# A change to a kernel

A Trainium2 kernel in raw Bass. Each change is traced through the code before it is run; then its result is given, and at the end why.

## The inputs

From the reference program:

~~~python
kernel_name = 'mk_vit_tower_d2_tok_img256_r4_a0c09e'
~~~

The reference program's inputs, by name, type and shape:

~~~text
x: float32 [8, 3, 128, 128]
L0_tok_Wp: float32 [768, 64]
L0_tok_bp: float32 [64]
L0_tok_W1: float32 [2, 64]
L0_tok_b1: float32 [64]
L0_tok_W2: float32 [64, 64]
L0_tok_b2: float32 [64]
L0_attn_Wq: float32 [512, 64]
L0_attn_Wk: float32 [64, 64]
L0_attn_Wv: float32 [64, 64]
L0_attn_Wo: float32 [64, 512]
L0_ffn_attention_mask: float32 [8, 1, 1, 1024]
L0_ffn_wr: float32 [64, 1]
L0_ffn_br: float32 [1]
L0_ffn_w1: float32 [64, 256]
L0_ffn_b1: float32 [256]
L0_ffn_w2: float32 [256, 64]
L0_ffn_b2: float32 [64]
L1_attn_edge_index: int32 [2, 16384]
L1_attn_edge_attr: float32 [16384, 3]
L1_attn_Wq: float32 [64, 64]
L1_attn_bq: float32 [64]
L1_attn_Wk: float32 [64, 64]
L1_attn_bk: float32 [64]
L1_attn_Wv: float32 [64, 64]
L1_attn_bv: float32 [64]
L1_attn_Wo: float32 [64, 64]
L1_attn_bo: float32 [64]
L1_attn_We: float32 [3, 8]
L1_attn_be: float32 [8]
L1_ffn_router_w: float32 [8, 64]
L1_ffn_w1: float32 [8, 64, 64]
L1_ffn_b1: float32 [8, 64]
L1_ffn_w2: float32 [8, 64, 64]
L1_ffn_b2: float32 [8, 64]
~~~

## The kernel

This version passes the check below. Parts that the changes do not touch are left out, as marked.

~~~python
import numpy as np
import concourse.bass as bass
from concourse import mybir
from contextlib import ExitStack
P = 128
BATCH, CH, SIDE, PATCH = 8, 3, 128, 16
NP = SIDE // PATCH
TOK = NP * NP
D = 64
HEADS = 8
HD = D // HEADS
EXPERTS = 8
HID = 4 * D
KX = CH * PATCH * PATCH // P
SC0 = 1.0 / float(np.sqrt(np.float32(8)))
SC0_INV = float(np.nextafter(np.float32(1) / np.float32(SC0), np.float32(4)))
FIELDS = {
    "wp": [("Wp", P, KX * D)],
    "pos": [("posW2", D + 2, D), ("posW1", 3, D), ("grid", 3, P)],
    "ident": [("ident", P, P), ("col_idx", P, 1), ("row_pow", P, 2)],
    "attn0": [("Wq0", P, 4 * D), ("Wk0", P, D), ("WoT", P, 4 * D)],
    "both": [("WvT", D, 2 * D), ("w1f", D, HID), ("wr", D, 1), ("Wq1", D, 2 * P), ("Wk1", D, 2 * P), ("Wv1", D, D)],
# ... lines 23 to 30 left out
TWICE = ("both", "expert")
def width(group):
    return sum(n for _, _, n in FIELDS[group])
def vit_tower(nc, I, packs, out):
# ... lines 35 to 38 left out
    ALU = mybir.AluOpType
    ACT = mybir.ActivationFunctionType
    X = mybir.AxisListType.X
    NT = BATCH * TOK
    SLOTS = NT // P
    HALF = NT // 2
    EDGES = I["L1_attn_edge_index"].shape[1]
    ROWE = EDGES // P
    KSEL = max(1, TOK // 2) - 1
    EPS = 1e-5
    WARM = 12
    EXPO = 127
    ABSENT = D * EXPO
    ctx = ExitStack()
    with ctx:
        def sb(name, shape, dt=fp32):
            return ctx.enter_context(nc.sbuf_tensor(name, shape, dt))
        def sem(name):
            return ctx.enter_context(nc.semaphore(name))
        pack = {g: sb(f"pack_{g}", [P, width(g)]) for g in FIELDS}
        at = {}
# ... lines 60 to 72 left out
        eye2, earlier = at["eye2"], at["earlier"]
# ... lines 74 to 76 left out
        rwT, b2e, b1e = at["rwT"], at["b2e"], at["b1e"]
# ... lines 78 to 84 left out
        sel3 = sb("sel3", [3 * EXPERTS, 4, P], bf16)
        ident_h = sb("ident_h", [P, P], bf16)
# ... lines 87 to 91 left out
        G = sb("G", [P, HEADS, D])
# ... lines 93 to 114 left out
        rs = [sb(f"rs{i}", [P, HALF]) for i in range(4)]
        xC = [sb(f"xC{i}", [P, HALF]) for i in range(4)]
        xS = sb("xS", [P, HALF])
        resT = sb("resT", [P, HALF])
# ... lines 119 to 121 left out
        bo1c = sb("bo1c", [1, D])
        bo_col = sb("bo_col", [P, 2])
        wB = sb("wB", [P, 4, TOK])
        gateB = sb("gateB", [P, HALF])
        yG = sb("yG", [P, HALF])
        q0 = sb("q0", [P, 2, 4, HALF])
        v0 = sb("v0", [P, 2, HALF])
        M0 = sb("M0", [P, SLOTS, D])
        ahead_h = sb("ahead_h", [P, 4, TOK], bf16)
        h4 = sb("h4", [P, SLOTS, D])
        top0 = sb("top0", [P, 3, SLOTS, HEADS])
        shift = sb("shift", [P, HEADS])
        E0 = sb("E0", [P, SLOTS, HEADS, TOK])
        WoS = sb("WoS", [P, SLOTS, HEADS, D])
        hid = sb("hid", [P, 2, NT])
        wdiag = sb("wdiag", [P, 4, TOK])
        wcol = sb("wcol", [P, 4])
        gap = sb("gap", [P, 4, TOK])
        gate_bar = sb("gate_bar", [P, TOK])
        qT1 = sb("qT1", [P, 2, NT])
        kT1 = sb("kT1", [P, 2, NT])
        vB = sb("vB", [P, BATCH, 4, 2 * (HD + 1)])
        top1 = sb("top1", [P, SLOTS, HEADS])
        E1 = sb("E1", [P, SLOTS, HEADS, TOK])
        ET = sb("ET", [P, SLOTS, 4, P])
        rden = sb("rden", [P, SLOTS, HEADS])
        ctxn = sb("ctxn", [P, SLOTS, D])
        ctxT = sb("ctxT", [D, NT])
        lg = sb("lg", [P, SLOTS, EXPERTS])
        lgd = sb("lgd", [P, SLOTS, EXPERTS])
        lgt = sb("lgt", [P, SLOTS, EXPERTS])
        better = sb("better", [P, 2, SLOTS * EXPERTS, EXPERTS])
        erank = sb("erank", [P, SLOTS * EXPERTS])
        esel = sb("esel", [P, SLOTS, EXPERTS])
        esum = sb("esum", [P, SLOTS])
        mhalf = sb("mhalf", [P, SLOTS, EXPERTS])
        bar = sb("bar", [P, EXPERTS, EXPERTS])
        comb = sb("comb", [P, SLOTS, EXPERTS])
        combT = sb("combT", [EXPERTS, NT])
        part = sb("part", [P, SLOTS, EXPERTS])
        comb3 = sb("comb3", [P, SLOTS, 3, EXPERTS], bf16)
        comb3T = sb("comb3T", [3 * EXPERTS, NT], bf16)
        ge = sb("ge", [P, 4, NT])
        gs = sb("gs", [P, 4, NT])
        yT = sb("yT", [P, 2, P])
        psum = ctx.enter_context(nc.psum_tensor("psum", [P, 8, 512], fp32))
        B = [psum[:, i, :] for i in range(8)]
        in_ids, in_wp, in_pos, in_ident, in_attn0, in_both, in_mid, in_expert, in_moe = (
            sem(f"in_{n}") for n in ("ids", "wp", "pos", "ident", "attn0", "both", "mid", "expert", "moe"))
        in_x = [sem(f"in_x{i}") for i in range(3)]
        in_attr, out_done = sem("in_attr"), sem("out_done")
        s_warm, const_edge, const_l1, const_moe = (sem(n) for n in ("warm_ready", "const_edge", "const_l1", "const_moe"))
        s_blk, s_centre = sem("mean64_ready"), sem("centre_ready")
# ... lines 175 to 192 left out
        s_cmp, s_rank, s_gate, s_yg, s_res = (sem("ahead_ready"), sem("rank_ps"), sem("gate_ready"), sem("gated_ready"),
                                              sem("residual_ready"))
        s_h2, s_woc, s_boc, s_boc_ev = sem("h2_ready"), sem("wo1_centred"), sem("bias_col_ps"), sem("bias_col_ready")
        s_vec = sem("vector_step")
        s_q1, s_q1_ev, s_k1, s_k1_ev = sem("q1_ps"), sem("q1_ready"), sem("k1_ps"), sem("k1_ready")
        s_v1, s_v1_ev = sem("v1_ps"), sem("v1_ready")
        s_sc1, s_mx1, s_sub1, s_exp1 = sem("scores1_ps"), sem("max1_done"), sem("shifted1"), sem("exp1_done")
        s_q1_v = sem("q1_ready_dve")
        s_et, s_et_ev_a, s_et_ev_v, s_av = sem("ET_ps"), sem("ET_ready_act"), sem("ET_ready_dve"), sem("ctx_ps")
        s_ctx, s_ctxT, s_ctxT_ev, s_res3 = sem("ctx_ready"), sem("ctxT_ps"), sem("ctxT_ready"), sem("residual3_ready")
        s_lg, s_lgd, s_lgt, s_comb = sem("logits_ps"), sem("logit_gap"), sem("logit_tanh"), sem("comb_ready")
        s_eh, s_eg, s_cr, s_gs = sem("expert_hid_ps"), sem("expert_gelu"), sem("comb_rep_ps"), sem("expert_scaled")
        s_bar = sem("bar_ready")
        s_ct, s_ct_ev, s_fin, s_yT_v, s_yT_a, s_yR, s_out_v, s_out_a = sem("combT_ps"), sem("combT_ready"), sem("moe_ps"), sem("result_dve"), sem("result_act"), sem("result_rows_ps"), sem("out_dve"), sem("out_act")
        s_c3, s_c3_ev = sem("comb3T_ps"), sem("comb3T_ready")
        C3 = B[3][0:3 * EXPERTS, 0:NT // 2].bitcast(bf16)
        block = ctx.enter_context(nc.Block())
        def bc(ap, axis, n):
            u = ap.unsqueeze(axis)
            shape = list(u.shape)
            shape[axis] = n
            return u.broadcast_to(shape)
        @block.sync
        def _(sp):
            def load(dst, src, s):
                sp.dma_start(dst, src).then_inc(s, 16)
            load(pack["wp"][:, :], packs["wp"], in_wp)
            for i in range(3):
                load(Xt[:, :, 2 * i:2 * i + 2, :], packs["x"][:, :, 2 * i:2 * i + 2, :], in_x[i])
            load(pack["attn0"][:, :], packs["attn0"], in_attn0)
            for c in range(2):
                load(pack["both"][c * D:(c + 1) * D, :], packs["both"][0:D, :], in_both)
            load(pack["mid"][:, :], packs["mid"], in_mid)
            for c in range(2):
                load(pack["expert"][c * D:(c + 1) * D, :], packs["expert"][0:D, :], in_expert)
            load(pack["moe"][:, :], packs["moe"], in_moe)
            out_v = out.rearrange("(c s b) t d -> s (b t) c d", c=2, s=2)
            h4_v = h4[:, :, :].rearrange("p (c s) d -> p s c d", c=2)
            sp.wait_ge(s_out_a, 1)
            sp.dma_start(out_v[0], h4_v[:, 0, :, :]).then_inc(out_done, 16)
            sp.wait_ge(s_out_v, 1)
            sp.dma_start(out_v[1], h4_v[:, 1, :, :]).then_inc(out_done, 16)
            sp.wait_ge(out_done, 32)
        @block.gpsimd
        def _(pool):
            gp = nc.gpsimd
            gp.iota(iota16[:, :, :], [[1, 16], [0, P]], base=0, channel_multiplier=0,
                    allow_small_or_imprecise_dtypes=True).then_inc(const_edge, 1)
            gp.memset(mean64[:, :], 0.0).then_inc(s_blk, 1)
            pool.wait_ge(s_blk, 1)
            for c in range(2):
                half = slice(c * D, (c + 1) * D)
                gp.memset(mean64[half, half], 1.0 / D).then_inc(s_blk, 1)
                pool.wait_ge(s_blk, c + 2)
            gp.memset(eps[:, :], EPS).then_inc(s_blk, 1)
            pool.wait_ge(in_ident, 16)
            gp.tensor_copy(row_pow[:, :], row_pow_f).then_inc(const_edge, 1)
            gp.tensor_copy(ident_h[:, :], ident).then_inc(const_moe, 1)
            gp.memset(ones_h[:, :], 1.0).then_inc(const_l1, 1)
            gp.memset(biasP[:, :, :], 0.0).then_inc(const_l1, 1)
            gp.memset(attr[:, :], 1.0).then_inc(const_l1, 1)
            gp.memset(vB[:, :, :, :], 0.0).then_inc(const_l1, 1)
            pool.wait_ge(const_l1, 4)
            for u in range(2):
                gp.memset(vB[u * TOK:(u + 1) * TOK, :, :, u * (HD + 1) + HD:u * (HD + 1) + HD + 1], 1.0).then_inc(const_l1, 1)
                pool.wait_ge(const_l1, 5 + u)
            pool.wait_ge(s_wsum, 3)
            gp.tensor_scalar(wmean[:, 0:KX], wsum[:, 0:KX], 1.0 / D, None, ALU.mult).then_inc(s_wmean, 1)
            gp.tensor_scalar(wmean[0:D + 2, KX:KX + 1], wsum[0:D + 2, KX:KX + 1], 1.0 / D, None, ALU.mult).then_inc(s_wmean, 1)
            def scaled_Wo(s, u, ready):
                pool.wait_ge(s_rinv, ready)
                gp.tensor_tensor(WoS[:, s, 4 * u:4 * u + 4, :].rearrange("p (b n) d -> p b n d", b=2),
                                 bc(WoT[:, 2 * u:2 * u + 2, :], 1, 2),
                                 bc(top0[:, 2, s, 4 * u:4 * u + 4].rearrange("p (b n) -> p b n", b=2), 3, D),
                                 ALU.mult).then_inc(s_wos, 1)
            scaled_Wo(0, 0, 1)
            scaled_Wo(0, 1, 2)
            scaled_Wo(1, 0, 3)
            scaled_Wo(1, 1, 3)
            scaled_Wo(2, 0, 4)
            scaled_Wo(3, 1, 5)
            pool.wait_ge(s_edge, 1)
            gp.indirect_dma_start(out=attr[:, 0:3], out_offset=None, in_=I["L1_attn_edge_attr"],
                                  in_offset=bass.IndirectOffsetOnAxis(ap=edge_u[:, 0:1], axis=0)).then_inc(in_attr, 16)
            pool.wait_ge(in_mid, 16)
            gp.tensor_scalar(gate_bar[:, :], earlier, -2e-38, None, ALU.mult).then_inc(s_gbar, 1)
            pool.wait_ge(s_h, 2)
            pool.wait_ge(s_x, 2)
            gp.tensor_tensor(resT[:, :], hT[1][:, :], xC[1][:, :], ALU.add).then_inc(s_res, 1)
            pool.wait_ge(in_moe, 16)
            gp.tensor_copy(sel3[:, :, :].rearrange("k q m -> k (q m)"), at["sel3"]).then_inc(const_moe, 1)
            gp.tensor_scalar(bar[:, :, :], earlier8, -2e-38, None, ALU.mult).then_inc(s_bar, 1)
            pool.wait_ge(s_yg, 1)
            pool.wait_ge(s_res, 1)
            gp.tensor_tensor(hT[2][:, :], resT[:, :], yG[:, :], ALU.add).then_inc(s_h2, 1)
            pool.wait_ge(s_hm_ev, 1)
            pool.wait_ge(s_h2, 1)
            gp.tensor_tensor(hM[:, :], hT[2][:, :], meanT[:, :], ALU.add).then_inc(s_h2, 1)
            pool.wait_ge(s_x, 4)
            pool.wait_ge(s_h2, 2)
            gp.tensor_tensor(resT3[:, :], hM[:, :], xC[3][:, :], ALU.add).then_inc(s_res3, 1)
        @block.scalar
        def _(act):
            sc = nc.scalar
            act.dma_start(ids[:, :], I["L1_attn_edge_index"][1, :].rearrange("(p e) -> p e", p=P)).then_inc(in_ids, 16)
            act.dma_start(pack["pos"][0:D + 2, :], packs["pos"][0:D + 2, :]).then_inc(in_pos, 16)
            act.dma_start(pack["ident"][:, :], packs["ident"]).then_inc(in_ident, 16)
            sc.preload_act_table_set("natural_log_exp_and_others")
            def deviation(k):
                HC, V = ((B[1], B[2]), (B[7], B[0]), (B[0], B[1]), (B[6], B[1]))[k]
                act.wait_ge(s_hc, k + 1)
                if k == 3:
                    act.wait_ge(s_boc_ev, 1)
                    sc.activation(sq[k][:, :], HC[:, 0:HALF], ACT.Square, bias=bo_col[:, 1:2]).then_inc(s_sq, 1)
                else:
                    sc.activation(sq[k][:, :], HC[:, 0:HALF], ACT.Square).then_inc(s_sq, 1)
                if k == 0:
                    sc.activation(hT[0][:, :], HC[:, 0:HALF], ACT.Copy).then_inc(s_h, 1)
                act.wait_ge(s_blk, 4)
                act.wait_ge(s_var, k + 1)
                sc.activation(lv[k][:, :], V[:, 0:HALF], ACT.Ln, bias=eps[:, 0:1]).then_inc(s_lv, 1)
                act.wait_ge(s_lv, k + 1)
                sc.activation(rs[k][:, :], lv[k][:, :], ACT.Exp, scale=-0.5).then_inc(s_rs, 1)
            act.wait_ge(s_posh, 1)
            sc.activation(posh[0:D, :], B[4][0:D, 0:P], ACT.Relu).then_inc(s_posh_ev, 1)
            deviation(0)
            for u in range(2):
                act.wait_ge(s_q0, 2 * u + 1)
                sc.activation(q0[:, 0, 2 * u:2 * u + 2, :], B[4 + u][:, :].rearrange("p (q t) -> p q t", q=2),
                              ACT.Copy).then_inc(s_q0_a, 1)
            act.wait_ge(s_v0, 1)
            sc.activation(v0[:, :, :], psum[:, 2:4, 0:HALF], ACT.Copy).then_inc(s_v0_ev, 1)
            def mixed(s):
                act.wait_ge(s_m0, s + 1)
                sc.activation(M0[:, s, :], B[2 * s][:, 0:D], ACT.Copy).then_inc(s_m0_ev, 1)
            act.wait_ge(s_shift, 1)
            for u in range(2):
                for i in range(4 * u, 4 * u + 4):
                    ins = sc.activation(E0[:, 0, i, :], B[i // 4][:, i % 4 * TOK:(i % 4 + 1) * TOK], ACT.Exp,
                                        bias=shift[:, i:i + 1], scale=SC0)
                ins.then_inc(s_exp0h, 1)
            for s in range(1, SLOTS):
                act.wait_ge(s_sub0, s)
                sc.activation(E0[:, s, :, :].rearrange("p (m q) t -> p m (q t)", m=2), psum[:, 2 * s:2 * s + 2, 0:HALF],
                              ACT.Exp, scale=SC0).then_inc(s_exp0, 1)
            mixed(0)
            act.wait_ge(s_rinv, 4)
            for i in range(4, HEADS):
                ins = sc.activation(WoS[:, 2, i, :], WoT[:, 2 + i % 2, :], ACT.Copy, scale=top0[:, 2, 2, i:i + 1])
# ... lines 342 to 344 left out
            mixed(3)
            act.wait_ge(in_mid, 16)
            sc.activation(bq_scaled[:, :], bq1, ACT.Copy, scale=SC0).then_inc(s_bq, 1)
            deviation(1)
            sc.preload_act_table(ACT.Gelu_apprx_tanh)
            for k in range(2):
                act.wait_ge(s_hid, k + 1)
                sc.activation(hid[:, k, :].rearrange("p (c t) -> p c t", c=2), psum[:, 4 * k:4 * k + 2, 0:HALF],
                              ACT.Gelu_apprx_tanh, bias=b1f[:, k:k + 1]).then_inc(s_gelu, 1)
            sc.preload_act_table_set("natural_log_exp_and_others")
            deviation(2)
            act.wait_ge(s_hm, 1)
            sc.activation(meanT[:, :], B[3][:, 0:HALF], ACT.Copy).then_inc(s_hm_ev, 1)
            act.wait_ge(s_bq, 1)
            for c, g, ready in ((0, 0, 1), (1, 0, 4), (1, 1, 4)):
                act.wait_ge(s_q1, ready)
                sc.activation(qT1[:, g, c * HALF:(c + 1) * HALF], B[4 + 2 * c][:, g * HALF:(g + 1) * HALF],
                              ACT.Identity, bias=bq_scaled[:, g:g + 1], scale=SC0).then_inc(s_q1_ev, 1)
            def exp1(s):
                act.wait_ge(s_sub1, s + 1)
                sc.activation(E1[:, s, :, :], E1[:, s, :, :], ACT.Exp).then_inc(s_exp1, 1)
            def et_copy(s):
                act.wait_ge(s_et, s + 1)
                bank = B[2 + s % 2]
                sc.activation(ET[:, s, :, :].rearrange("p q n -> p (q n)"), bank[:, :], ACT.Copy).then_inc(s_et_ev_a, 1)
            exp1(0)
            exp1(1)
# ... lines 372 to 376 left out
            for c in range(2):
                act.wait_ge(s_ctxT, c + 1)
                bank = (B[7], B[0])[c]
                sc.activation(ctxT[:, c * HALF:(c + 1) * HALF], bank[0:D, 0:HALF], ACT.Copy).then_inc(s_ctxT_ev, 1)
            deviation(3)
            sc.preload_act_table(ACT.Gelu)
            act.wait_ge(in_moe, 16)
            for q in range(4):
                if q == 2:
                    act.wait_ge(s_lgd, 1)
                    sc.activation(lgt[:, :, :], lgd[:, :, :], ACT.Tanh, scale=0.5).then_inc(s_lgt, 1)
                act.wait_ge(s_eh, q // 2 + 1)
                first, at_ = 4 + q // 2 * 2, q % 2 * HALF
                sc.activation(ge[:, q, :].rearrange("p (c t) -> p c t", c=2), psum[:, first:first + 2, at_:at_ + HALF],
                              ACT.Gelu, bias=b1e[:, q:q + 1]).then_inc(s_eg, 1)
            act.wait_ge(s_ct, 1)
            sc.activation(combT[:, :], B[1][0:EXPERTS, :], ACT.Copy).then_inc(s_ct_ev, 1)
            act.wait_ge(s_fin, 1)
            sc.activation(yT[:, 0, :], B[4][:, 0:P], ACT.Identity, bias=bo_col[:, 0:1]).then_inc(s_yT_a, 1)
            act.wait_ge(s_yR, 1)
            sc.activation(h4[:, :, :].rearrange("p (c s) d -> p s c d", c=2)[:, 0, :, :],
                          B[6][:, 0:P].rearrange("p (c d) -> p c d", c=2), ACT.Copy).then_inc(s_out_a, 1)
        @block.vector
        def _(dve):
            ve = nc.vector
            step = [0]
            def link(ins):
                step[0] += 1
                ins.then_inc(s_vec, 1)
                dve.wait_ge(s_vec, step[0])
            ve.memset(warm[:, :], 0.0).then_inc(s_warm, 1)
            ve.memset(posh[D:D + 2, :], 1.0).then_inc(s_warm, 1)
            dve.wait_ge(in_ids, 16)
            link(ve.tensor_scalar(idf[:, 0, :], ids[:, :], 0.0, float(TOK), ALU.is_lt, ALU.mult))
            link(ve.tensor_tensor(idf[:, 1, :], ids[:, :], idf[:, 0, :], ALU.add))
            link(ve.tensor_scalar(idf[:, 2, :], idf[:, 1, :], float(TOK), -1.0, ALU.min, ALU.max))
            for k in range(4):
                ins = ve.tensor_scalar(idb[:, k, :], idf[:, 2, :], float(-16 * k), None, ALU.add)
            link(ins)
            dve.wait_ge(const_edge, 1)
            def hot(k):
                ve.tensor_tensor(onehot[:, 16 * k:16 * k + 16, :], bc(idb[:, k, :], 1, 16), iota16[:, :, :],
                                 ALU.is_equal).then_inc(s_hot, 1)
            def centred(dst, src, sums, n):
                ve.tensor_reduce(sums, src, X, ALU.add).then_inc(s_wsum, 1)
                dve.wait_ge(s_wsum, n)
                ve.scalar_tensor_tensor(dst, bc(sums, len(src.shape) - 1, D), -1.0 / D, src, ALU.mult, ALU.add).then_inc(s_wpc, 1)
# ... lines 424 to 435 left out
            def normal(k):
                HC = (B[1], B[7], B[0])[k]
                dve.wait_ge(s_hc, k + 1)
                dve.wait_ge(s_rs, k + 1)
                ve.tensor_tensor(xC[k][:, :], HC[:, 0:HALF], rs[k][:, :], ALU.mult).then_inc(s_x, 1)
            dve.wait_ge(s_g, 1)
            ve.tensor_copy(G[:, 0:HEADS:2, :], B[6][:, 0:256].rearrange("p (q c) -> p q c", c=D)).then_inc(s_g_ev, 1)
            ve.tensor_copy(G[:, 1:HEADS:2, :], B[5][:, 0:256].rearrange("p (q c) -> p q c", c=D)).then_inc(s_g_ev, 1)
            normal(0)
            for c in range(2):
                there, here = slice(c * D, (c + 1) * D), slice((1 - c) * D, (2 - c) * D)
                ve.tensor_tensor(xS[there, :], B[1][here, 0:HALF], rs[0][here, :], ALU.mult).then_inc(s_xs, 1)
            dve.wait_ge(s_expo, 4)
            ve.tensor_scalar(expo[:, :, :], B[0][:, 0:2 * TOK].bitcast(i32).rearrange("p (j u) -> p j u", u=2),
                             23, None, ALU.logical_shift_right).then_inc(s_expo_ev, 1)
            for u in range(2):
                dve.wait_ge(s_q0, 2 * u + 2)
                ve.tensor_copy(q0[:, 1, 2 * u:2 * u + 2, :], B[6 + u][:, :].rearrange("p (q t) -> p q t", q=2)).then_inc(s_q0_v, 1)
            def softmax0_max(s):
                S = psum[:, 2 * s:2 * s + 2, 0:HALF].rearrange("p m (q t) -> p m q t", t=TOK)
                dve.wait_ge(s_sc0, s + 1)
                ve.tensor_reduce(top0[:, 0, s, :].rearrange("p (m q) -> p m q", m=2), S, X, ALU.max,
                                 negate=True).then_inc(s_mx0, 1)
            def softmax0_sum(s, heads, done):
                ve.tensor_reduce(top0[:, 1, s, heads], E0[:, s, heads, :], X, ALU.add).then_inc(s_sum0, 1)
                dve.wait_ge(s_sum0, done)
                ve.reciprocal(top0[:, 2, s, heads], top0[:, 1, s, heads]).then_inc(s_rinv, 1)
            softmax0_max(0)
            dve.wait_ge(s_mx0, 1)
            ve.tensor_scalar(shift[:, :], top0[:, 0, 0, :], SC0, None, ALU.mult).then_inc(s_shift, 1)
            softmax0_max(1)
            softmax0_max(2)
# ... lines 468 to 503 left out
            dve.wait_ge(s_boc, 1)
            ve.tensor_copy(bo_col[:, :], B[2][:, HALF:HALF + 2]).then_inc(s_boc_ev, 1)
            normal(1)
            dve.wait_ge(s_wr, 1)
            dve.wait_ge(in_mid, 16)
            W = B[2][:, 0:HALF].rearrange("p (b n) -> p b n", n=TOK)
# ... lines 510 to 525 left out
            ve.tensor_scalar(biasP[:, :, :].rearrange("j g (h k) -> j g h k", h=4)[:, :, :, HD:HD + 1].rearrange("j g h k -> j g (h k)"),
                             B[7][0:TOK, D:D + HEADS].rearrange("j (g h) -> j g h", g=2), edge[:, 1:2], None, ALU.mult).then_inc(s_biasP, 1)
            dve.wait_ge(s_kb, 1)
            for g in range(2):
# ... lines 530 to 546 left out
            def softmax1_shift(s):
                c, j = s // 2, s % 2
                S = psum[:, 4 * c:4 * c + 4, j * P:(j + 1) * P].rearrange("p q (g t) -> p q g t", t=TOK)
                top = top1[:, s, :].rearrange("p (q g) -> p q g", g=2)
                dve.wait_ge(s_sc1, c + 1)
                ve.tensor_reduce(top, S, X, ALU.max).then_inc(s_mx1, 1)
                dve.wait_ge(s_mx1, s + 1)
                ve.tensor_tensor(E1[:, s, :, :].rearrange("p (q g) t -> p q g t", g=2), S, bc(top, 3, TOK),
                                 ALU.subtract).then_inc(s_sub1, 1)
            for s in range(SLOTS):
                softmax1_shift(s)
            dve.wait_ge(s_v1, 2)
            for u in range(2):
                half = slice(u * TOK, (u + 1) * TOK)
                ins = ve.tensor_tensor(vB[half, :, :, u * (HD + 1):u * (HD + 1) + HD].rearrange("p (c b) q k -> p c b q k", c=2),
                                       psum[half, 0:2, 0:HALF].rearrange("p c (b q k) -> p c b q k", b=4, k=HD)[:, :, :, 4 * u:4 * u + 4, :],
                                       bc(bc(bv_rep[half, :].rearrange("p (q k) -> p q k", k=HD)[:, 4 * u:4 * u + 4, :], 1, 4), 1, 2),
                                       ALU.add)
            ins.then_inc(s_v1_ev, 1)
            dve.wait_ge(s_et, 4)
            ve.tensor_copy(ET[:, 3, :, :].rearrange("p q n -> p (q n)"), B[3][:, :]).then_inc(s_et_ev_v, 1)
            for c in range(2):
                sl = slice(2 * c, 2 * c + 2)
                C = (B[4], B[5])[c][:, 0:2 * HEADS * (HD + 1)].rearrange("p (s q k) -> p s q k", s=2, k=HD + 1)
                dve.wait_ge(s_av, c + 1)
                link(ve.reciprocal(rden[:, sl, :], C[:, :, :, HD]))
                for g in range(2):
                    ins = ve.tensor_tensor(ctxn[:, sl, 32 * g:32 * g + 32].rearrange("p s (q k) -> p s q k", k=HD),
                                           C[:, :, g:HEADS:2, 0:HD], bc(rden[:, sl, g:HEADS:2], 3, HD), ALU.mult)
                ins.then_inc(s_ctx, 1)
            dve.wait_ge(s_hc, 4)
            dve.wait_ge(s_boc_ev, 1)
            dve.wait_ge(s_rs, 4)
            ve.scalar_tensor_tensor(xC[3][:, :], B[6][:, 0:HALF], bo_col[:, 1:2], rs[3][:, :], ALU.add, ALU.mult).then_inc(s_x, 1)
            dve.wait_ge(s_lg, 1)
            link(ve.tensor_copy(lg[:, :, :].rearrange("p (c j) e -> p c (j e)", c=2), psum[:, 2:4, 0:2 * EXPERTS]))
            dve.wait_ge(in_moe, 16)
            other = bc(lg[:, :, :], 2, EXPERTS)
            own = bc(lg[:, :, :], 3, EXPERTS)
            bt = [better[:, n, :, :].rearrange("p (s e) f -> p s e f", e=EXPERTS) for n in range(2)]
            link(ve.tensor_tensor(bt[0], other, own, ALU.subtract))
            dve.wait_ge(s_bar, 1)
            link(ve.tensor_tensor(bt[1], bt[0], bc(bar[:, :, :], 1, SLOTS), ALU.is_gt))
            link(ve.tensor_reduce(erank[:, :], better[:, 1, :, :], X, ALU.add))
            lgs = lg[:, :, :].rearrange("p s e -> p (s e)")
            sel = esel[:, :, :].rearrange("p s e -> p (s e)")
            link(ve.scalar_tensor_tensor(sel, erank[:, :], 2.0, lgs, ALU.is_lt, ALU.mult))
            link(ve.tensor_reduce(esum[:, :], esel[:, :, :], X, ALU.add))
            ve.scalar_tensor_tensor(lgd[:, :, :], lg[:, :, :], 2.0, bc(esum[:, :], 2, EXPERTS), ALU.mult,
                                    ALU.subtract).then_inc(s_lgd, 1)
            link(ve.tensor_scalar(mhalf[:, :, :].rearrange("p s e -> p (s e)"), erank[:, :], 2.0, 0.5, ALU.is_lt, ALU.mult))
            dve.wait_ge(s_lgt, 1)
            ve.scalar_tensor_tensor(comb[:, :, :], lgt[:, :, :], 1.0, mhalf[:, :, :], ALU.add, ALU.mult).then_inc(s_comb, 1)
            ve.scalar_tensor_tensor(comb3[:, :, 0, :], lgt[:, :, :], 1.0, mhalf[:, :, :], ALU.add, ALU.mult).then_inc(s_comb, 1)
            dve.wait_ge(s_comb, 2)
            ve.tensor_tensor(comb3[:, :, 1, :], comb[:, :, :], comb3[:, :, 0, :], ALU.subtract).then_inc(s_comb, 1)
            ve.tensor_tensor(part[:, :, :], comb[:, :, :], comb3[:, :, 0, :], ALU.subtract).then_inc(s_comb, 1)
            dve.wait_ge(s_comb, 4)
            ve.tensor_tensor(comb3[:, :, 2, :], part[:, :, :], comb3[:, :, 1, :], ALU.subtract).then_inc(s_comb, 1)
            dve.wait_ge(s_c3, 1)
            ve.tensor_copy(comb3T[:, :], C3[:, :]).then_inc(s_c3_ev, 1)
            for q in range(4):
                dve.wait_ge(s_eg, q + 1)
                dve.wait_ge(s_cr, q + 1)
                parts = [tile.rearrange("p (c s t) -> p c s t", c=2, s=2)
                         for tile in (gs[:, q, :], ge[:, q, :], (B[2], B[0], B[1], B[3])[q])]
                for js in (slice(0, 2),) if q < 3 else (slice(0, 1), slice(1, 2)):
                    o, i, w = (tile[:, :, js, :] for tile in parts)
                    ve.tensor_tensor(o, i, w, ALU.mult).then_inc(s_gs, 1)
            dve.wait_ge(s_fin, 2)
            ve.tensor_scalar(yT[:, 1, :], B[5][:, 0:P], bo_col[:, 0:1], None, ALU.add).then_inc(s_yT_v, 1)
            dve.wait_ge(s_yR, 2)
            ve.tensor_copy(h4[:, :, :].rearrange("p (c s) d -> p s c d", c=2)[:, 1, :, :],
                           B[7][:, 0:P].rearrange("p (c d) -> p c d", c=2)).then_inc(s_out_v, 1)
        @block.tensor
        def _(pe):
            mm = nc.tensor.matmul
            rows = [slice(c * D, (c + 1) * D) for c in range(2)]
            def tr(o, i, n):
                return nc.tensor.transpose(o, i, ident[0:n, 0:n])
            def keep_clock(bank, n):
                for _ in range(n):
                    mm(B[bank][:, :], lhsT=warm[:, 0:P], rhs=warm[:, :], start=True, stop=True)
            pe.wait_ge(s_warm, 1)
            keep_clock(1, WARM - 2)
            def embed(q):
                for c in range(2):
                    ins = mm(B[1][rows[c], 0:HALF], lhsT=Wpc[:, q, :], rhs=Xt[:, c, q, :], start=(q == 0), stop=(q == KX - 1))
                return ins
            def last_rows(k):
                pe.wait_ge(s_hot, k + 1)
                pe.wait_ge(const_edge, 2)
                for j in range(16 * k, 16 * k + 16):
                    ins = mm(B[0][:, 2 * j:2 * j + 2], lhsT=onehot[:, j, :], rhs=row_pow[:, :], start=True, stop=True)
                ins.then_inc(s_expo, 1)
            def head_products(k):
                for c in range(2):
                    mm(B[6][rows[c], k * D:(k + 1) * D], lhsT=Wq0[0:D, k, :], rhs=Wk0[0:D, :], start=True, stop=True)
                    ins = mm(B[5][rows[c], k * D:(k + 1) * D], lhsT=Wq0[D:P, k, :], rhs=Wk0[D:P, :], start=True, stop=True)
                return ins
            def token_mean(q):
                pe.wait_ge(s_wmean, 1)
                for c in range(2):
                    ins = mm(B[3][rows[c], 0:HALF], lhsT=wmean[:, q:q + 1].broadcast_to([P, D]), rhs=Xt[:, c, q, :],
                             start=False, stop=(q == KX - 1), skip_group_check=True)
                return ins
# ... lines 653 to 712 left out
            def shift0(s):
                pe.wait_ge(s_mx0, s + 1)
                for m in range(2):
                    ins = mm(B[2 * s + m][:, 0:HALF], lhsT=ident, rhs=bc(top0[:, 0, s, 4 * m:4 * m + 4], 2, TOK),
                             start=False, stop=True, skip_group_check=True)
                ins.then_inc(s_sub0, 1)
# ... lines 719 to 731 left out
            def out0(s):
                c, j = s // 2, s % 2
                pe.wait_ge(s_m0_ev, s + 1)
                pe.wait_ge(s_v0_ev, 1)
                pe.wait_ge(s_exp0, 2)
                for b in range(2):
                    tok = slice((2 * j + b) * TOK, (2 * j + b + 1) * TOK)
                    ins = mm(B[1 + 4 * b][rows[c], j * TOK:(j + 1) * TOK], lhsT=M0[rows[b], s, :], rhs=v0[rows[b], c, tok],
                             start=True, stop=True)
                ins.then_inc(s_o0, 1)
# ... lines 742 to 766 left out
            pe.wait_ge(s_key, 1)
            tr(B[2][0:TOK, 0:P], last[:, 0, :], P).then_inc(s_keyT, 1)
            token_mean(0)
            pe.wait_ge(s_centre, 1)
# ... lines 771 to 797 left out
            pe.wait_ge(const_l1, 3)
            tr(B[7][0:4, 0:TOK], attr[:, :], TOK).then_inc(s_attrT, 1)
            token_mean(3)
            for k in range(2):
# ... lines 802 to 852 left out
            def values1(c):
                pe.wait_ge(s_sub1, 2)
                for b in range(4):
                    for u in range(2):
                        ins = mm(B[c][rows[u], b * D:(b + 1) * D], lhsT=xC[2][rows[c], b * TOK:(b + 1) * TOK],
                                 rhs=Wv1[rows[c], :], start=True, stop=True)
                ins.then_inc(s_v1, 1)
            def probsT(s):
                pe.wait_ge(s_exp1, s + 1)
                bank = B[2 + s % 2]
                for q in range(4):
                    ins = tr(bank[:, q * P:(q + 1) * P], E1[:, s, 2 * q:2 * q + 2, :], P)
                ins.then_inc(s_et, 1)
# ... lines 866 to 880 left out
            pe.wait_ge(s_q1_ev, 3)
            keep_clock(4, 6)
            scores1(1)
            pe.wait_ge(s_sub1, 2)
            probsT(0)
            keep_clock(3, 2)
            probsT(1)
            values1(0)
            values1(1)
            pe.wait_ge(s_et_ev_a, 1)
            keep_clock(2, 1)
            probsT(2)
            pe.wait_ge(s_sub1, 4)
# ... lines 894 to 900 left out
            for c in range(2):
                pe.wait_ge(s_ctx, c + 1)
                for j in range(2):
                    ins = tr((B[7], B[0])[c][0:D, j * P:(j + 1) * P], ctxn[:, 2 * c + j, :], P)
                ins.then_inc(s_ctxT, 1)
                if c == 0:
                    keep_clock(3, 2)
            keep_clock(3, 1)
            for c in range(2):
                pe.wait_ge(s_ctxT_ev, c + 1)
                ins = mm(B[6][rows[c], 0:HALF], lhsT=Wo1c[:, :], rhs=ctxT[:, c * HALF:(c + 1) * HALF], start=False, stop=True,
                         skip_group_check=True)
            ins.then_inc(s_hc, 1)
            keep_clock(3, 2)
            pe.wait_ge(s_sq, 4)
            mm(B[1][:, 0:HALF], lhsT=mean64[:, :], rhs=sq[3][:, :], start=True, stop=True).then_inc(s_var, 1)
            keep_clock(2, 5)
            pe.wait_ge(in_expert, 32)
            pe.wait_ge(s_x, 4)
            for s in range(SLOTS):
                c, j = s // 2, s % 2
                ins = mm(B[2 + c][:, j * EXPERTS:(j + 1) * EXPERTS], lhsT=xC[3][rows[c], j * P:(j + 1) * P], rhs=rwT[rows[c], :],
                         start=True, stop=True)
            ins.then_inc(s_lg, 1)
            for q in range(4):
                for c in range(2):
                    ins = mm(B[4 + q // 2 * 2 + c][:, q % 2 * HALF:(q % 2 + 1) * HALF], lhsT=w1e[rows[c], 2 * q:2 * q + 2, :],
                             rhs=xC[3][rows[c], :], start=True, stop=True)
                if q % 2 == 1:
                    ins.then_inc(s_eh, 1)
            Y = (B[4], B[5])
            blocks = [slice(j * P, (j + 1) * P) for j in range(2)]
            keep_clock(0, 3)
            pe.wait_ge(s_eg, 2)
            pe.wait_ge(s_res3, 1)
            for j in range(2):
                mm(Y[j][:, 0:P], lhsT=ident, rhs=resT3[:, blocks[j]], start=True, stop=False, skip_group_check=True)
                for c in range(2):
                    mm(Y[j][rows[c], 0:P], lhsT=Wo1, rhs=ctxT[:, c * HALF + j * P:c * HALF + (j + 1) * P], start=False, stop=False,
                       skip_group_check=True)
            keep_clock(0, 2)
            pe.wait_ge(s_comb, 1)
            for s in range(SLOTS):
                ins = tr(B[1][0:EXPERTS, s * P:(s + 1) * P], comb[:, s, :], P)
            ins.then_inc(s_ct, 1)
            pe.wait_ge(s_comb, 5)
            pe.wait_ge(const_moe, 2)
            for s in range(SLOTS):
                ins = nc.tensor.transpose(C3[:, s * P:(s + 1) * P], comb3[:, s, :, :], ident_h[:, :])
            ins.then_inc(s_c3, 1)
            keep_clock(2, 2)
            pe.wait_ge(s_c3_ev, 1)
            for q in range(4):
                if q == 2:
                    pe.wait_ge(s_ct_ev, 1)
                mm((B[2], B[0], B[1], B[3])[q][:, :], lhsT=sel3[:, q, :], rhs=comb3T[:, :], start=True, stop=True).then_inc(s_cr, 1)
            pe.wait_ge(s_eg, 4)
            keep_clock(6, 3)
            for j in range(2):
                for c in range(2):
                    mm(Y[j][rows[c], 0:P], lhsT=b2e, rhs=combT[:, c * HALF + j * P:c * HALF + (j + 1) * P], start=False, stop=False,
                       skip_group_check=True)
            for q in range(4):
                for j in range(2):
                    pe.wait_ge(s_gs, q + 1 if q < 3 else 4 + j)
                    for c in range(2):
                        ins = mm(Y[j][rows[c], 0:P], lhsT=w2e[:, q, :], rhs=gs[:, q, c * HALF + j * P:c * HALF + (j + 1) * P],
                                 start=False, stop=(q == 3), skip_group_check=True)
                    if q == 3:
                        ins.then_inc(s_fin, 1)
            pe.wait_ge(s_yT_a, 1)
            tr(B[6][:, 0:P], yT[:, 0, :], P).then_inc(s_yR, 1)
            pe.wait_ge(s_yT_v, 1)
            tr(B[7][:, 0:P], yT[:, 1, :], P).then_inc(s_yR, 1)
_OUTS = [((8, 64, 64), 'float32')]
def kernel(**inputs):
    import numpy as _np
    import concourse.bacc as _bacc
    from concourse import mybir as _mybir
    from concourse.bass_utils import run_bass_kernel_spmd as _run
    nc = _bacc.Bacc("TRN2", target_bir_lowering=False, num_devices=1)
    I = {name: _np.asarray(value) for name, value in inputs.items()}
    f4 = _np.float32
    def blocks(a, axis):
        a = _np.moveaxis(a, axis, -1)
        o = _np.zeros(a.shape[:-1] + (2, 4, 32), f4)
        o[..., :HD] = a.reshape(a.shape[:-1] + (2, 4, HD))
        return o.reshape(a.shape[:-1] + (2, P))
    n = _np.arange(NP, dtype=f4) / f4(NP - 1)
    t = _np.arange(P) % TOK
    grid = _np.stack([_np.tile(_np.repeat(n, NP), 2), _np.tile(_np.tile(n, NP), 2), _np.ones(P, f4)])
# ... lines 992 to 999 left out
    e8 = _np.arange(EXPERTS)
    sel3 = _np.zeros((3 * EXPERTS, EXPERTS, D), f4)
    sel3[_np.arange(3 * EXPERTS), _np.tile(e8, 3)] = 1
    wo = I["L0_attn_Wo"].reshape(D, TOK, 2, 2, 2)
    fields = {
        "Wp": I["L0_tok_Wp"].reshape(KX, P, D).transpose(1, 0, 2),
        "posW2": _np.concatenate([I["L0_tok_W2"], I["L0_tok_b2"][None], I["L0_tok_bp"][None]]),
        "posW1": _np.concatenate([I["L0_tok_W1"], I["L0_tok_b1"][None]]),
        "grid": grid,
        "ident": _np.eye(P, dtype=f4),
# ... lines 1010 to 1012 left out
        "WoT": wo.transpose(3, 1, 4, 2, 0),
        "col_idx": r.astype(f4)[:, None],
        "row_pow": row_pow,
        "w1f": I["L0_ffn_w1"],
# ... lines 1017 to 1045 left out
        for name, rows, cols in parts:
# ... lines 1047 to 1053 left out
    for name in list(arrays):
        a = arrays.pop(name)
        arrays[f"in_{name}_dram"] = a
        packs[name] = nc.dram_tensor(f"in_{name}_dram", a.shape, _mybir.dt.from_np(a.dtype), kind="ExternalInput").ap()
    args = {}
    for name in ("L1_attn_edge_index", "L1_attn_edge_attr"):
        a = _np.ascontiguousarray(I[name])
        arrays[f"in_{name}_dram"] = a
        args[name] = nc.dram_tensor(f"in_{name}_dram", a.shape, _mybir.dt.from_np(a.dtype), kind="ExternalInput").ap()
    outs = []
    for i, (shape, dtype) in enumerate(_OUTS):
        dt = _mybir.dt.from_np(_np.dtype(dtype))
        outs.append(nc.dram_tensor(f"out_{i}_dram", shape, dt, kind="ExternalOutput").ap())
# ... lines 1067 to 1070 left out
~~~

## The check

Each version is built for the chip and then run in the instruction-level simulator with its race detector on. The run must end, and the outputs must be finite and agree with the reference within bounds. A version can fail by a data race, a semaphore race, a deadlock, NaN or inf, wrong values, a read of memory that it has not written, or a refusal by the build. The simulator fills memory that was never written with NaN and refuses most reads of bytes that still belong to an earlier tile.

## Change 1, to the kernel above

~~~diff
--- before.py
+++ after.py
@@ -148,6 +148,7 @@
         ctxn = sb("ctxn", [P, SLOTS, D])
         ctxT = sb("ctxT", [D, NT])
         lg = sb("lg", [P, SLOTS, EXPERTS])
+        rwB = sb("rwB", [P, 2 * EXPERTS])
         lgd = sb("lgd", [P, SLOTS, EXPERTS])
         lgt = sb("lgt", [P, SLOTS, EXPERTS])
         better = sb("better", [P, 2, SLOTS * EXPERTS, EXPERTS])
@@ -202,10 +203,12 @@
         s_ctx, s_ctxT, s_ctxT_ev, s_res3 = sem("ctx_ready"), sem("ctxT_ps"), sem("ctxT_ready"), sem("residual3_ready")
         s_lg, s_lgd, s_lgt, s_comb = sem("logits_ps"), sem("logit_gap"), sem("logit_tanh"), sem("comb_ready")
         s_eh, s_eg, s_cr, s_gs = sem("expert_hid_ps"), sem("expert_gelu"), sem("comb_rep_ps"), sem("expert_scaled")
-        s_bar = sem("bar_ready")
+        s_bar, s_rwb = sem("bar_ready"), sem("router_ready")
         s_ct, s_ct_ev, s_fin, s_yT_v, s_yT_a, s_yR, s_out_v, s_out_a = sem("combT_ps"), sem("combT_ready"), sem("moe_ps"), sem("result_dve"), sem("result_act"), sem("result_rows_ps"), sem("out_dve"), sem("out_act")
         s_c3, s_c3_ev = sem("comb3T_ps"), sem("comb3T_ready")
         C3 = B[3][0:3 * EXPERTS, 0:NT // 2].bitcast(bf16)
+        out_v = out.rearrange("(c s b) t d -> s (b t) c d", c=2, s=2)
+        h4_v = h4[:, :, :].rearrange("p (c s) d -> p s c d", c=2)
         block = ctx.enter_context(nc.Block())
         def bc(ap, axis, n):
             u = ap.unsqueeze(axis)
@@ -226,12 +229,8 @@
             for c in range(2):
                 load(pack["expert"][c * D:(c + 1) * D, :], packs["expert"][0:D, :], in_expert)
             load(pack["moe"][:, :], packs["moe"], in_moe)
-            out_v = out.rearrange("(c s b) t d -> s (b t) c d", c=2, s=2)
-            h4_v = h4[:, :, :].rearrange("p (c s) d -> p s c d", c=2)
             sp.wait_ge(s_out_a, 1)
             sp.dma_start(out_v[0], h4_v[:, 0, :, :]).then_inc(out_done, 16)
-            sp.wait_ge(s_out_v, 1)
-            sp.dma_start(out_v[1], h4_v[:, 1, :, :]).then_inc(out_done, 16)
             sp.wait_ge(out_done, 32)
         @block.gpsimd
         def _(pool):
@@ -281,6 +280,12 @@
             gp.tensor_tensor(resT[:, :], hT[1][:, :], xC[1][:, :], ALU.add).then_inc(s_res, 1)
             pool.wait_ge(in_moe, 16)
             gp.tensor_copy(sel3[:, :, :].rearrange("k q m -> k (q m)"), at["sel3"]).then_inc(const_moe, 1)
+            pool.wait_ge(in_expert, 32)
+            gp.memset(rwB[:, :], 0.0).then_inc(s_rwb, 1)
+            pool.wait_ge(s_rwb, 1)
+            for c in range(2):
+                half = slice(c * D, (c + 1) * D)
+                gp.tensor_copy(rwB[half, c * EXPERTS:(c + 1) * EXPERTS], rwT[half, :]).then_inc(s_rwb, 1)
             gp.tensor_scalar(bar[:, :, :], earlier8, -2e-38, None, ALU.mult).then_inc(s_bar, 1)
             pool.wait_ge(s_yg, 1)
             pool.wait_ge(s_res, 1)
@@ -390,12 +395,13 @@
                 sc.activation(ge[:, q, :].rearrange("p (c t) -> p c t", c=2), psum[:, first:first + 2, at_:at_ + HALF],
                               ACT.Gelu, bias=b1e[:, q:q + 1]).then_inc(s_eg, 1)
             act.wait_ge(s_ct, 1)
-            sc.activation(combT[:, :], B[1][0:EXPERTS, :], ACT.Copy).then_inc(s_ct_ev, 1)
+            sc.activation(combT[:, :], B[2][0:EXPERTS, :], ACT.Copy).then_inc(s_ct_ev, 1)
             act.wait_ge(s_fin, 1)
-            sc.activation(yT[:, 0, :], B[4][:, 0:P], ACT.Identity, bias=bo_col[:, 0:1]).then_inc(s_yT_a, 1)
+            sc.activation(yT[:, 0, :], B[0][:, 0:P], ACT.Identity, bias=bo_col[:, 0:1]).then_inc(s_yT_a, 1)
             act.wait_ge(s_yR, 1)
-            sc.activation(h4[:, :, :].rearrange("p (c s) d -> p s c d", c=2)[:, 0, :, :],
-                          B[6][:, 0:P].rearrange("p (c d) -> p c d", c=2), ACT.Copy).then_inc(s_out_a, 1)
+            sc.activation(h4_v[:, 0, :, :], B[2][:, 0:P].rearrange("p (c d) -> p c d", c=2), ACT.Copy).then_inc(s_out_a, 1)
+            act.wait_ge(s_out_v, 1)
+            act.dma_start(out_v[1], h4_v[:, 1, :, :]).then_inc(out_done, 16)
         @block.vector
         def _(dve):
             ve = nc.vector
@@ -579,7 +585,7 @@
             dve.wait_ge(s_rs, 4)
             ve.scalar_tensor_tensor(xC[3][:, :], B[6][:, 0:HALF], bo_col[:, 1:2], rs[3][:, :], ALU.add, ALU.mult).then_inc(s_x, 1)
             dve.wait_ge(s_lg, 1)
-            link(ve.tensor_copy(lg[:, :, :].rearrange("p (c j) e -> p c (j e)", c=2), psum[:, 2:4, 0:2 * EXPERTS]))
+            link(ve.tensor_copy(lg[:, :, :].rearrange("p s e -> p (s e)"), B[2][:, 0:SLOTS * EXPERTS]))
             dve.wait_ge(in_moe, 16)
             other = bc(lg[:, :, :], 2, EXPERTS)
             own = bc(lg[:, :, :], 3, EXPERTS)
@@ -609,15 +615,14 @@
                 dve.wait_ge(s_eg, q + 1)
                 dve.wait_ge(s_cr, q + 1)
                 parts = [tile.rearrange("p (c s t) -> p c s t", c=2, s=2)
-                         for tile in (gs[:, q, :], ge[:, q, :], (B[2], B[0], B[1], B[3])[q])]
+                         for tile in (gs[:, q, :], ge[:, q, :], B[4 + q])]
                 for js in (slice(0, 2),) if q < 3 else (slice(0, 1), slice(1, 2)):
                     o, i, w = (tile[:, :, js, :] for tile in parts)
                     ve.tensor_tensor(o, i, w, ALU.mult).then_inc(s_gs, 1)
             dve.wait_ge(s_fin, 2)
-            ve.tensor_scalar(yT[:, 1, :], B[5][:, 0:P], bo_col[:, 0:1], None, ALU.add).then_inc(s_yT_v, 1)
+            ve.tensor_scalar(yT[:, 1, :], B[1][:, 0:P], bo_col[:, 0:1], None, ALU.add).then_inc(s_yT_v, 1)
             dve.wait_ge(s_yR, 2)
-            ve.tensor_copy(h4[:, :, :].rearrange("p (c s) d -> p s c d", c=2)[:, 1, :, :],
-                           B[7][:, 0:P].rearrange("p (c d) -> p c d", c=2)).then_inc(s_out_v, 1)
+            ve.tensor_copy(h4_v[:, 1, :, :], B[3][:, 0:P].rearrange("p (c d) -> p c d", c=2)).then_inc(s_out_v, 1)
         @block.tensor
         def _(pe):
             mm = nc.tensor.matmul
@@ -915,47 +920,44 @@
             pe.wait_ge(s_sq, 4)
             mm(B[1][:, 0:HALF], lhsT=mean64[:, :], rhs=sq[3][:, :], start=True, stop=True).then_inc(s_var, 1)
             keep_clock(2, 5)
-            pe.wait_ge(in_expert, 32)
+            pe.wait_ge(s_rwb, 3)
             pe.wait_ge(s_x, 4)
-            for s in range(SLOTS):
-                c, j = s // 2, s % 2
-                ins = mm(B[2 + c][:, j * EXPERTS:(j + 1) * EXPERTS], lhsT=xC[3][rows[c], j * P:(j + 1) * P], rhs=rwT[rows[c], :],
+            for j in range(2):
+                ins = mm(B[2][:, 2 * j * EXPERTS:2 * (j + 1) * EXPERTS], lhsT=xC[3][:, j * P:(j + 1) * P], rhs=rwB[:, :],
                          start=True, stop=True)
             ins.then_inc(s_lg, 1)
+            pe.wait_ge(in_expert, 32)
             for q in range(4):
                 for c in range(2):
                     ins = mm(B[4 + q // 2 * 2 + c][:, q % 2 * HALF:(q % 2 + 1) * HALF], lhsT=w1e[rows[c], 2 * q:2 * q + 2, :],
                              rhs=xC[3][rows[c], :], start=True, stop=True)
                 if q % 2 == 1:
                     ins.then_inc(s_eh, 1)
-            Y = (B[4], B[5])
+            Y = (B[0], B[1])
             blocks = [slice(j * P, (j + 1) * P) for j in range(2)]
-            keep_clock(0, 3)
-            pe.wait_ge(s_eg, 2)
             pe.wait_ge(s_res3, 1)
             for j in range(2):
                 mm(Y[j][:, 0:P], lhsT=ident, rhs=resT3[:, blocks[j]], start=True, stop=False, skip_group_check=True)
                 for c in range(2):
                     mm(Y[j][rows[c], 0:P], lhsT=Wo1, rhs=ctxT[:, c * HALF + j * P:c * HALF + (j + 1) * P], start=False, stop=False,
                        skip_group_check=True)
-            keep_clock(0, 2)
-            pe.wait_ge(s_comb, 1)
-            for s in range(SLOTS):
-                ins = tr(B[1][0:EXPERTS, s * P:(s + 1) * P], comb[:, s, :], P)
-            ins.then_inc(s_ct, 1)
+            keep_clock(3, 1)
             pe.wait_ge(s_comb, 5)
             pe.wait_ge(const_moe, 2)
-            for s in range(SLOTS):
-                ins = nc.tensor.transpose(C3[:, s * P:(s + 1) * P], comb3[:, s, :, :], ident_h[:, :])
+            for j in range(2):
+                for c in range(2):
+                    ins = nc.tensor.transpose(C3[:, c * HALF + j * P:c * HALF + (j + 1) * P], comb3[:, 2 * j + c, :, :], ident_h[:, :])
             ins.then_inc(s_c3, 1)
-            keep_clock(2, 2)
+            for j in range(2):
+                for c in range(2):
+                    ins = tr(B[2][0:EXPERTS, c * HALF + j * P:c * HALF + (j + 1) * P], comb[:, 2 * j + c, :], P)
+            ins.then_inc(s_ct, 1)
             pe.wait_ge(s_c3_ev, 1)
             for q in range(4):
-                if q == 2:
-                    pe.wait_ge(s_ct_ev, 1)
-                mm((B[2], B[0], B[1], B[3])[q][:, :], lhsT=sel3[:, q, :], rhs=comb3T[:, :], start=True, stop=True).then_inc(s_cr, 1)
-            pe.wait_ge(s_eg, 4)
-            keep_clock(6, 3)
+                if q % 2 == 0:
+                    pe.wait_ge(s_eg, q + 2)
+                mm(B[4 + q][:, :], lhsT=sel3[:, q, :], rhs=comb3T[:, :], start=True, stop=True).then_inc(s_cr, 1)
+            pe.wait_ge(s_ct_ev, 1)
             for j in range(2):
                 for c in range(2):
                     mm(Y[j][rows[c], 0:P], lhsT=b2e, rhs=combT[:, c * HALF + j * P:c * HALF + (j + 1) * P], start=False, stop=False,
@@ -969,9 +971,9 @@
                     if q == 3:
                         ins.then_inc(s_fin, 1)
             pe.wait_ge(s_yT_a, 1)
-            tr(B[6][:, 0:P], yT[:, 0, :], P).then_inc(s_yR, 1)
+            tr(B[2][:, 0:P], yT[:, 0, :], P).then_inc(s_yR, 1)
             pe.wait_ge(s_yT_v, 1)
-            tr(B[7][:, 0:P], yT[:, 1, :], P).then_inc(s_yR, 1)
+            tr(B[3][:, 0:P], yT[:, 1, :], P).then_inc(s_yR, 1)
 _OUTS = [((8, 64, 64), 'float32')]
 def kernel(**inputs):
     import numpy as _np
~~~

### Trace

1. The hunks in order.
- New SBUF tile `rwB`, [128, 16] fp32, 64 bytes per partition.
- New semaphore `s_rwb`; `out_v` and `h4_v` move above the Block.
- The second output DMA leaves `sp`; `sp` still waits `out_done` 32.
- Pool: waits `in_expert`, memsets `rwB`, makes two half copies.
- ACT: `combT` from B[2], `yT[:,0]` from B[0], `h4` from B[2], then the second output DMA after `s_out_v`.
- DVE: `lg` from B[2] columns 0:32; gate products from B[4+q]; `yT[:,1]` from B[1]; `h4` from B[3].
- PE: two router matmuls with K=128; `Y` in B[0], B[1]; the `s_eg` 2 wait and several `keep_clock` calls go or move; transposes use slot 2j+c; comb replicas go to B[4+q]; result rows go to B[2], B[3].

2. `rwB` bytes. Pool runs `gp.memset(rwB...)` (s_rwb 1), `pool.wait_ge(s_rwb, 1)`, then copies. c=0 writes partitions 0:64, columns 0:8; c=1 writes partitions 64:128, columns 8:16. Counts are 2, then 3. Can the wait for 1 be met by another increment? The copies sit behind it on the same queue, so only the memset meets it. The Trainium skill warns that consecutive Pool instructions do not order different Q7 cores; the wait between memset and copies covers that, and the two copies are disjoint. `rwT` halves come from the two `expert` loads, 16 each, behind `in_expert` 32. PE waits `s_rwb` 3, which is all three increments. The operands are SBUF only, legal on Pool.

3. Could the new Pool wait close a cycle? Before it stand `s_h` 2, `s_x` 2 and `in_moe`, all waited on already in that position. `in_expert` is a load issued by `sp` with no wait ahead of it in the printed loads. The new instructions precede `pool.wait_ge(s_yg, 1)`, and PE's wait on `s_rwb` comes far later. No cycle.

4. Router values. j=0: lhsT `xC[3][:, 0:128]` (K=128, M=128), rhs [128, 16], output B[2] columns 0:16. j=1: columns 16:32. Columns 0:8 of each take rows 0:64 (c=0), columns 8:16 take c=1, because the other block is zero and `xC[3]` is fully written by the [P, HALF] operation. Flattened, the slot is 2j+c; previously it was 2c+j. Does the second `start=True` spoil the first output? It clears bits over the bank, not data, and nothing accumulates there. `lg` flattened as `s e` gives 32 columns, matching `SLOTS * EXPERTS`.

5. Is any later consumer still on the old slot order? Rank, `esum`, `lgd`, `mhalf`, `lgt`, `comb`, `comb3` treat slots alike and keep the index. The orders meet tokens again at the transposes: `comb[:, 2 * j + c, :]` goes to `c * HALF + j * P`. Trips: (0,0) slot 0 to 0; (0,1) slot 1 to 256; (1,0) slot 2 to 128; (1,1) slot 3 to 384. C3 uses the same mapping. `combT` and `comb3T` are therefore in the token order that `gs` and the b2e matmuls use. Nothing else printed reads `comb` by slot.

6. B[2] logits. Last prior touch by PE is `keep_clock(2, 5)`, unchanged. DVE reads B[2] after `s_lg`. PE next writes B[2] in `tr(B[2][0:EXPERTS...` after `s_comb` 5. That count needs all five comb increments, each downstream of the linked `lg` copy. In between, the expert matmuls use banks 4 to 7, Y banks 0 and 1, `keep_clock(3, 1)` bank 3. No collision.

7. `Y` in B[0] and B[1], with `s_eg` 2 removed. Who last used them? B[0] held ctxT for c=1, read by ACT, `s_ctxT_ev` 2, waited on by PE before the output projection. B[1] held the variance, read by the ACT Ln; PE's `pe.wait_ge(s_x, 4)` needs DVE's `xC[3]`, which waits `s_rs` 4, whose Exp waits `s_lv` 4. Both reads are finished. The removed `s_eg` wait protected Y in banks 4 and 5 from the gelu reads; Y is no longer there. `resT3` keeps its `s_res3` wait.

8. Does anything clear Y's bits mid-accumulation? After the identity matmul with start=True in B[0] and B[1], the printed writes are: the `Wo1` products into Y with start=False, keep_clock B[3], C3 B[3], comb transpose B[2], replicas B[4] to B[7], then Y with start=False. No start enters banks 0 or 1. The identity matmul covers all 128 partitions and columns 0:128, so every later add finds a set bit.

9. B[3]. Its last reader before this part is the DVE copy of ET[3]; the PE already clocks B[3] after `s_ctx`, and that copy is ahead of ctxn on DVE. `keep_clock(3, 1)` then C3 transposes are both PE, in issue order. C3 is 512 bf16 columns wide, all four blocks written. DVE reads it at `s_c3` 1 while PE transposes into B[2], a different bank.

10. Replicas in B[4+q]. Gelu q=0,1 read banks 4 and 5; q=2,3 read 6 and 7. The loop waits `s_eg` 2 before q=0 (B[4], B[5]) and `s_eg` 4 before q=2 (B[6], B[7]). Trip q=1 writes B[5] under the count 2: both readers of bank 5 are done. DVE reads B[4+q] after `s_cr` q+1 while PE writes a later bank, and nothing overwrites these banks afterwards.

11. Deadlock through the tail? PE waits `s_eg` 4; ACT reaches q=2 after `s_lgd`, which DVE emits before the C3 copy. ACT then waits `s_ct`, already issued by PE ahead of `s_c3_ev`. PE waits `s_ct_ev` after the replicas; ACT supplies it with no further need. DVE's `s_gs` needs only `s_eg` and `s_cr`. The old `s_comb` 1 is subsumed by 5. The chain ends.

12. Result rows. `s_fin` 1 follows the last Y[0] matmul; ACT reads B[0] while PE works on B[1]. DVE reads B[1] at `s_fin` 2. The transpose into B[2] follows `s_ct_ev`, so the combT read is over; B[3] follows `s_c3_ev`. ACT reads B[2] at `s_yR` 1 while PE writes B[3]; DVE reads B[3] at 2.

13. Output DMAs. `sp` sends slice 0 after `s_out_a`; ACT sends slice 1 after `s_out_v`, written by DVE. Two queues raise `out_done`: can 32 be met early? The total of all increments is 32, so it needs both full sixteens, and there is no intermediate wait. The Trainium skill advises one semaphore per in-flight DMA because partial counts mix; here only the full sum is used. ACT may issue HWDGE DMAs. `out_v` and `h4_v` are built after `h4` exists.

14. Lines for scores1 and the context product are left out; they precede this region and are not altered. Growth is 64 bytes, so the space sum is skipped.

15. No fault remains. The riskiest access is Y's write into B[1] after the variance read; `pe.wait_ge(s_x, 4)` closes it. The shared `out_done` is next, closed by the total of 32. The forecast is that the version passes.

Verdict before the run: it passes the check (chance of passing: 88 in 100).

### Result

The version failed with a data race.

~~~text
RaceCondition: Serialization hazard (Pool instruction with Q7 core 4 reading SBUF partitions 64-79 then Pool instruction with Q7 core 0 reading SBUF partitions 64-79): the earlier instruction completes at semaphore $112 >= 16 and engine Pool has only waited for $112 >= 0 when the current instruction issues; two Q7 cores both reading, or both writing, the same 16 SBUF partitions at the same time can corrupt data and hang the Pool engine (seen on trn2 hardware). Make the Pool engine wait for the earlier instruction's completion before it issues the current one.
Earlier instruction:
I-106 :  PL DMACopy out=[dt.float32@attr_set:[[4, 64], [1, 3]]] in=[dt.float32@in_L1_attn_edge_attr_dram_set:[[3, 16384], [1, 3]], dt.uint32@edge_u_set:[[1, 64], [1, 1]], R[Pool_last_index_104]] queue=qPoolDynamic mode=Copy oob_is_err=True cce_op=AluOpType.bypass single_packet=False ant_dge_precooked=False  update:S[in_attr]+=16
Current instruction:
I-118 :  PL TensorCopy out=[dt.float32@rwB_set+1032:[[16, 64], [1, 8]]] in=[dt.float32@pack_expert_set+33280:[[520, 64], [1, 8]]]  update:S[router_ready]++1
~~~

## Trying a fix

The message pairs I-106, the gather into `attr`, with I-118, the `c=1` copy into `rwB`. The gather completes at `in_attr` 16, for which Pool never waits. The copy starts at partition 64, and Q7 cores are counted from there, so core 0 reads 64-79, which the message gives to core 4 for the gather. The added copy `gp.tensor_copy(rwB[half, ...` set this off; `s_rwb` 1 proves the memset finished, not the DMA. The same slip stands behind it: `bar` runs on all 128 partitions, so core 4 takes 64-79 while core 0 may still be in the `c=1` copy. A repair by waits alone, in this order of Pool instructions, must wait for `in_attr` 16 before the copies and for `s_rwb` 3 before `bar`. Waits on Pool keep the router tile and its producer.

~~~diff
--- before.py
+++ after.py
@@ -282,4 +282,5 @@
             gp.tensor_copy(sel3[:, :, :].rearrange("k q m -> k (q m)"), at["sel3"]).then_inc(const_moe, 1)
             pool.wait_ge(in_expert, 32)
+            pool.wait_ge(in_attr, 16)
             gp.memset(rwB[:, :], 0.0).then_inc(s_rwb, 1)
             pool.wait_ge(s_rwb, 1)
@@ -287,4 +288,5 @@
                 half = slice(c * D, (c + 1) * D)
                 gp.tensor_copy(rwB[half, c * EXPERTS:(c + 1) * EXPERTS], rwT[half, :]).then_inc(s_rwb, 1)
+            pool.wait_ge(s_rwb, 3)
             gp.tensor_scalar(bar[:, :, :], earlier8, -2e-38, None, ALU.mult).then_inc(s_bar, 1)
             pool.wait_ge(s_yg, 1)
~~~

The gather is complete before any `rwB` instruction, and both shifted copies are complete before `bar` returns to the unshifted core layout. Neither wait closes a cycle: the gather was issued earlier on Pool, and `s_rwb` reaches 3 through Pool alone. The counts are 16 from one DMA and 1 plus 2 from the memset and copies. The remaining risk is a fault hidden in the rearranged banks or the tail, which the recount leaves small. Chance of passing: 89 in 100.

The patched version passed the check.

The run confirms that the reported race is gone and that the reordered banks and slots pass; it was not run on a chip. The patch cures the fault. The wait before `bar` was not tested alone: the run does not show its need, which rests on the rule in the message. "both shifted copies" is wrong: the `c=0` copy starts at partition 0. "must wait" before the copies is too wide: a wait just before the `c=1` copy would do. Pool gives up any overlap of the gather with the memset and the `c=0` copy.

## Why change 1 failed

The rule that decides is that no two Q7 cores may read the same 16 partitions unordered, nor both write them; it comes from the message. Before the change, the Pool compute instructions printed after the gather start at partition 0 where their slices show it, so each core keeps to its own partitions and needs no wait on the gather.

The hazard is real on trn2. Whether this pair would overlap on a chip is unclear: the printed index operand spans 64 partitions, and the message does not show why core 4 reads the upper group for it. The Trainium skill's GPSIMD page says a pair of Q7 cores generates the descriptors.

The trace in hindsight. Step 2 went wrong. It closed the Pool block with "the wait between memset and copies covers that, and the two copies are disjoint", testing the bytes of `rwB` and the arrival of `rwT`. It did not ask whether shared reads count, or which Q7 cores serve an operand that starts at 64. It never asked which earlier Pool instruction was still open, nor whether `bar`, the next one, returns to a different core layout.

Step 3 looked back at the waits before the new block, but only for a cycle, and so passed over the indirect DMA. Step 15 was therefore false in "No fault remains" and in its forecast, and it named Y's write into B[1] as the riskiest access instead of the new c=1 copy.

The printed code showed the contrast. The half-partition Pool writes of the passing kernel, `mean64[half, half]` and `vB[u * TOK:...]`, stand before that DMA, and each is followed by a wait for its completion. Those after it, such as `resT`, `sel3` and `hM`, write from partition 0. The patched version confirms that the bank and slot changes of steps 4 to 13 meet the check.

To carry over. When a change makes Pool operands start at different partitions, recount the Q7 cores from each start. Check the new instruction against the Pool work before it, indirect DMAs included, and the Pool work after it against the new one.
